# A change to a kernel

A Trainium2 kernel in Tile for eight cores. Each change is traced through the code before it is run; then its result is given, and at the end why.

## The inputs

From the reference program:

~~~python
kernel_name = 'mk_sandwich_d1_jaxref_r8_e8132b'
~~~

The reference program's inputs, by name, type and shape, before any split over the cores:

~~~text
L0_attn_hidden_states: bfloat16 [2, 512, 512]
L0_attn_in_proj_w: bfloat16 [18560, 512]
L0_attn_conv_w: bfloat16 [10240, 1, 4]
L0_attn_conv_b: bfloat16 [10240]
L0_attn_dt_bias: bfloat16 [128]
L0_attn_A_log: bfloat16 [128]
L0_attn_D: bfloat16 [128]
L0_attn_norm_w: bfloat16 [8192]
L0_attn_out_proj_w: bfloat16 [512, 8192]
L0_ffn_base_W: bfloat16 [512, 512]
L0_ffn_gate_W: bfloat16 [28, 512]
L0_ffn_lora_A: bfloat16 [28, 8, 512]
L0_ffn_lora_B: bfloat16 [28, 512, 8]
~~~

## The kernel

This version passes the check below.

~~~python
import concourse.bass as bass
import concourse.tile as tile
from concourse import mybir
ALL = ("core_a", "core_b", "hbm")
BF = mybir.dt.bfloat16
F32 = mybir.dt.float32
U32 = mybir.dt.uint32
AF = mybir.ActivationFunctionType
OP = mybir.AluOpType
GROUPS = [list(range(8))]
def input_shard_spec():
    return {
        "L0_attn_dt_bias": (ALL,),
        "L0_attn_A_log": (ALL,),
        "L0_attn_D": (ALL,),
        "L0_attn_norm_w": (ALL,),
        "L0_attn_out_proj_w": (None, ALL),
    }
def kernel(tc: tile.TileContext, ins: dict, outs: list) -> None:
    nc = tc.nc
    out = outs[0]
    x_in = ins["L0_attn_hidden_states"]
    W = ins["L0_attn_in_proj_w"]
    conv_w = ins["L0_attn_conv_w"]
    conv_b = ins["L0_attn_conv_b"]
    V, S, G, T, Y = nc.vector, nc.scalar, nc.gpsimd, nc.tensor, nc.sync
    EPS = 1e-5
    PE_CONV = {7, 8, 9}
    ET = mybir.EngineType
    RS512 = 512.0 ** -0.5
    with (
        tc.sbuf_pool(name="const", bufs=1) as cp,
        tc.sbuf_pool(name="work", bufs=2) as wp,
        tc.sbuf_pool(name="w1", bufs=1) as w1,
        tc.sbuf_pool(name="w3", bufs=3) as w3,
        tc.psum_pool(name="psA", bufs=8) as psA,
        tc.manual_schedule(engines={ET.PE, ET.Activation, ET.DVE, ET.Pool}),
    ):
        pid = Y.partition_id()
        xt = [cp.tile([128, 4, 512], BF, name=f"xt{b}") for b in range(2)]
        def load_x(b, t0, n):
            S.dma_start(
                out=xt[b][:, t0 : t0 + n, :],
                in_=x_in[b, 128 * t0 : 128 * (t0 + n), :].rearrange("(t p) f -> p t f", p=128),
            )
        alog_bf = cp.tile([128, 16], BF, name="alog_bf")
        dtb_bf = cp.tile([128, 16], BF, name="dtb_bf")
        load_x(0, 0, 2)
        load_x(0, 2, 2)
        S.dma_start(out=alog_bf[:], in_=ins["L0_attn_A_log"][:].partition_broadcast(128))
        load_x(1, 0, 2)
        load_x(1, 2, 2)
        S.dma_start(out=dtb_bf[:], in_=ins["L0_attn_dt_bias"][:].partition_broadcast(128))
        WTdt = cp.tile([128, 4, 16], BF, name="WTdt")
        WTbc = cp.tile([128, 4, 256], BF, name="WTbc")
        WTx = cp.tile([128, 4, 1024], BF, name="WTx")
        WTg = cp.tile([128, 4, 1024], BF, name="WTg")
        def load_wg(q):
            Y.dma_start_transpose(
                out=WTg[:, :, 256 * q : 256 * q + 256],
                in_=W[bass.ds(pid * 1024 + 256 * q, 256), :],
            )
        load_wg(0)
        load_wg(1)
        load_wg(2)
        load_wg(3)
        Y.dma_start_transpose(out=WTbc[:, :, 0:128], in_=W[bass.ds(pid * 128 + 16384, 128), :])
        Y.dma_start_transpose(out=WTbc[:, :, 128:256], in_=W[bass.ds(pid * 128 + 17408, 128), :])
        Y.dma_start_transpose(out=WTdt[:], in_=W[bass.ds(pid * 16 + 18432, 16), :])
        cw_bf = cp.tile([128, 10, 4], BF, name="cw_bf")
        cb_bf = cp.tile([128, 10], BF, name="cb_bf")
        Y.dma_start(out=cw_bf[:, 8, :], in_=conv_w[bass.ds(pid * 128 + 8192, 128), 0, :])
        Y.dma_start(out=cw_bf[:, 9, :], in_=conv_w[bass.ds(pid * 128 + 9216, 128), 0, :])
        Y.dma_start(
            out=cw_bf[:, 0:8, :],
            in_=conv_w[bass.ds(pid * 1024, 1024), 0, :].rearrange("(c p) k -> p c k", p=128),
        )
        with nc.allow_non_contiguous_dma(reason="small per-channel vectors"):
            Y.dma_start(out=cb_bf[:, 8:9], in_=conv_b[bass.ds(pid * 128 + 8192, 128)].unsqueeze(1))
            Y.dma_start(out=cb_bf[:, 9:10], in_=conv_b[bass.ds(pid * 128 + 9216, 128)].unsqueeze(1))
            Y.dma_start(
                out=cb_bf[:, 0:8],
                in_=conv_b[bass.ds(pid * 1024, 1024)].rearrange("(c p) -> p c", p=128),
            )
        for q in range(4):
            Y.dma_start_transpose(
                out=WTx[:, :, 256 * q : 256 * q + 256],
                in_=W[bass.ds(pid * 1024 + (8192 + 256 * q), 256), :],
            )
        ones = cp.tile([128, 128], BF, name="ones")
        ident = cp.tile([128, 128], BF, name="ident")
        Um = cp.tile([128, 128], BF, name="Um")
        SL = cp.tile([128, 128], BF, name="SL")
        V.memset(ones[:], 1.0)
        mhalf = cp.tile([128, 4], F32, name="mhalf")
        V.memset(mhalf[:], -0.5)
        one_c = cp.tile([128, 1], F32, name="one_c")
        V.memset(one_c[:], 1.0)
        G.affine_select(out=ident[:], in_=ones[:], pattern=[[1, 128]], base=0, channel_multiplier=-1,
                        compare_op=OP.is_equal, fill=0.0)
        def rpow(dst, ms_ap, eps):
            p, n = dst.shape[0], dst.shape[1]
            tmp = wp.tile([128, 4], F32, name="rs_tmp", tag="rs_tmp")
            G.tensor_scalar(out=tmp[:p, 0:n], in0=ms_ap, scalar1=eps, scalar2=None, op0=OP.add)
            G.tensor_tensor(out=dst, in0=tmp[:p, 0:n], in1=mhalf[:p, 0:n], op=OP.pow)
        xT = [cp.tile([128, 4, 512], BF, name=f"xT{b}") for b in range(2)]
        ln_mv, ln_rs = {}, {}
        def ln_stats(b, g):
            mv = cp.tile([128, 2, 2], F32, name=f"ln_mv{b}{g}")
            rs = cp.tile([128, 2], F32, name=f"ln_rs{b}{g}")
            for u in range(2):
                st = wp.tile([128, 6], F32, name="ln_st", tag="ln_st")
                V.bn_stats(out=st[:], in_=xt[b][:, 2 * g + u, :])
                V.bn_aggr(out=mv[:, u, :], in_=st[:])
            rpow(rs[:], mv[:, :, 1], EPS)
            ln_mv[b, g], ln_rs[b, g] = mv, rs
        def ln_apply(b, t, dve_evac=False):
            mv, rs, u = ln_mv[b, t // 2], ln_rs[b, t // 2], t % 2
            xh = wp.tile([128, 512], BF, name="xh", tag="xh")
            V.tensor_scalar(out=xh[:], in0=xt[b][:, t, :], scalar1=mv[:, u, 0:1], scalar2=rs[:, u : u + 1],
                            op0=OP.subtract, op1=OP.mult)
            ps = psA.tile([128, 4, 128], BF, name="ps_xT", tag="A")
            for k in range(4):
                T.transpose(ps[:, k, :], xh[:, 128 * k : 128 * k + 128], ident[:])
            if dve_evac:
                V.tensor_copy(out=xT[b][:, :, 128 * t : 128 * t + 128], in_=ps[:])
            else:
                S.activation(xT[b][:, :, 128 * t : 128 * t + 128], ps[:], AF.Copy)
        cw = cp.tile([128, 10, 4], F32, name="cw")
        cb = cp.tile([128, 10], F32, name="cb")
        dtb = cp.tile([128, 16], F32, name="dtb")
        negA = cp.tile([128, 16], F32, name="negA")
        D_f = cp.tile([128, 8], F32, name="D_f")
        nw = cp.tile([128, 8], F32, name="nw")
        D_bf = cp.tile([128, 8], BF, name="D_bf")
        nw_bf = cp.tile([128, 8], BF, name="nw_bf")
        diag = {}
        for ct in sorted(PE_CONV):
            diag[ct] = cp.tile([128, 4, 128], BF, name=f"diag{ct}")
        def make_diag(ct):
            G.affine_select(out=diag[ct][:], in_=cw[:, ct, :].unsqueeze(2).to_broadcast([128, 4, 128]),
                            pattern=[[0, 4], [1, 128]], base=0, channel_multiplier=-1, compare_op=OP.is_equal, fill=0.0)
        z = w1.tile([128, 8, 16], F32, name="dt_z")
        nz = w1.tile([128, 8, 16], F32, name="dt_nz")
        dtl = w1.tile([128, 8, 16], F32, name="dt_l")
        dt = cp.tile([128, 8, 16], F32, name="dt")
        dtA = cp.tile([128, 8, 16], BF, name="dtA")
        ea = cp.tile([128, 3, 8, 16], F32, name="ea")
        wd = cp.tile([128, 8, 16], F32, name="wd")
        def dt_mm():
            ps = psA.tile([128, 8, 16], F32, name="ps_dt", tag="A")
            for b in range(2):
                for t in range(4):
                    for k in range(4):
                        T.matmul(ps[:, 4 * b + t, :], lhsT=xT[b][:, k, 128 * t : 128 * t + 128], rhs=WTdt[:, k, :],
                                 start=(k == 0), stop=(k == 3))
            V.tensor_tensor(out=z[:], in0=ps[:], in1=dtb[:].unsqueeze(1).to_broadcast([128, 8, 16]), op=OP.add)
            V.scalar_tensor_tensor(out=nz[:], in0=z[:], scalar=-1.0, in1=z[:], op0=OP.mult, op1=OP.min)
        def dt_softplus():
            S.activation(nz[:], nz[:], AF.Exp)
            S.activation(dtl[:], nz[:], AF.Ln, bias=one_c[:])
        def dt_decay():
            V.scalar_tensor_tensor(out=dt[:], in0=z[:], scalar=0.0, in1=dtl[:], op0=OP.max, op1=OP.add)
            V.tensor_tensor(out=dtA[:], in0=dt[:], in1=negA[:].unsqueeze(1).to_broadcast([128, 8, 16]), op=OP.mult)
        def dt_cs():
            ps2 = psA.tile([128, 3, 128], F32, name="ps_cs", tag="A")
            for i, m in enumerate((Um, ones, SL)):
                T.matmul(ps2[:, i, :], lhsT=m[:], rhs=dtA[:].rearrange("p a b -> p (a b)"), start=True, stop=True)
            S.activation(ea[:].rearrange("p a b c -> p a (b c)"), ps2[:], AF.Exp)
            V.tensor_tensor(out=wd[:], in0=ea[:, 2, :, :], in1=dt[:], op=OP.mult)
        xcm = [cp.tile([128, 10, 512], BF, name=f"xcm{b}") for b in range(2)]
        xtok = [cp.tile([128, 4, 1024], BF, name=f"xtok{b}") for b in range(2)]
        btok = [cp.tile([128, 4, 128], BF, name=f"btok{b}") for b in range(2)]
        NX = 3
        xraw = [cp.tile([128, 4 + 512], BF, name=f"xraw{i}") for i in range(NX)]
        for i in range(NX):
            V.memset(xraw[i][:, 0:4], 0.0)
        cnt = [0]
        pend = []
        def flush(n=0):
            while len(pend) > n:
                pend.pop(0)()
        def x_done(b, ct):
            if ct < 8:
                Y.dma_start_transpose(out=xtok[b][:, :, 128 * ct : 128 * ct + 128], in_=xcm[b][:, ct, :])
            elif ct == 8:
                Y.dma_start_transpose(out=btok[b][:], in_=xcm[b][:, 8, :])
        def proj_ct(b, ct, dve_first=False, dve_evac=False):
            ps = psA.tile([128, 512], F32, name="ps_x", tag="A")
            for k in range(4):
                w = WTx[:, k, 128 * ct : 128 * ct + 128] if ct < 8 else WTbc[:, k, 128 * (ct - 8) : 128 * (ct - 7)]
                T.matmul(ps[:], lhsT=w, rhs=xT[b][:, k, :], start=(k == 0), stop=(k == 3))
            if ct in PE_CONV:
                xr = xraw[cnt[0] % NX]
                cnt[0] += 1
                if dve_evac:
                    V.tensor_copy(out=xr[:, 4:], in_=ps[:])
                else:
                    S.activation(xr[:, 4:], ps[:], AF.Copy)
                def second():
                    ps2 = psA.tile([128, 512], F32, name="ps_c", tag="A")
                    for k in range(4):
                        T.matmul(ps2[:], lhsT=diag[ct][:, k, :], rhs=xr[:, 1 + k : 513 + k], start=(k == 0),
                                 stop=(k == 3))
                    S.activation(xcm[b][:, ct, :], ps2[:], AF.Silu, bias=cb[:, ct : ct + 1])
                    x_done(b, ct)
            else:
                acc = w3.tile([128, 512], F32, name="cacc", tag="cacc")
                if dve_first:
                    V.tensor_scalar(out=acc[:], in0=ps[:], scalar1=cw[:, ct, 3:4], scalar2=cb[:, ct : ct + 1],
                                    op0=OP.mult, op1=OP.add)
                else:
                    S.activation(acc[:], ps[:], AF.Identity, bias=cb[:, ct : ct + 1], scale=cw[:, ct, 3:4])
                for k in (2, 1, 0):
                    s = 3 - k
                    V.scalar_tensor_tensor(out=acc[:, s:], in0=ps[:, : 512 - s], scalar=cw[:, ct, k : k + 1],
                                           in1=acc[:, s:], op0=OP.mult, op1=OP.add)
                def second():
                    S.activation(xcm[b][:, ct, :], acc[:], AF.Silu)
                    x_done(b, ct)
            pend.append(second)
        gt = [cp.tile([128, 4, 1024], BF, name=f"gt{b}") for b in range(2)]
        def proj_gate(b, t, h):
            ps = psA.tile([128, 512], F32, name="ps_g", tag="A")
            for k in range(4):
                T.matmul(ps[:], lhsT=xT[b][:, k, 128 * t : 128 * t + 128], rhs=WTg[:, k, 512 * h : 512 * h + 512],
                         start=(k == 0), stop=(k == 3))
            S.activation(gt[b][:, t, 512 * h : 512 * h + 512], ps[:], AF.Silu)
        diagD = cp.tile([128, 8, 128], BF, name="diagD")
        WoT = cp.tile([128, 8, 512], BF, name="WoT")
        part = xT
        Rt, xdt, GTmt, Mt, yst, vt, vTt, rrt, zt, dect, state, Lt = ({} for _ in range(12))
        bt = lambda i: (i // 4, i % 4)
        def make_R(i):
            b, t = bt(i)
            Rt[i] = w3.tile([128, 16, 128], BF, name="R", tag="R")
            G.affine_select(out=Rt[i][:], in_=dtA[:, i, :].unsqueeze(2).to_broadcast([128, 16, 128]),
                            pattern=[[0, 16], [1, 128]], base=0, channel_multiplier=-1, compare_op=OP.is_ge, fill=0.0)
        def xv(i):
            b, t = bt(i)
            return xtok[b][:, t, :].rearrange("p (h d) -> p h d", d=64)
        def make_xd(i, eng):
            xdt[i] = w3.tile([128, 16, 64], BF, name="xd", tag="xd")
            eng.tensor_tensor(out=xdt[i][:], in0=xv(i), in1=wd[:, i, :].unsqueeze(2).to_broadcast([128, 16, 64]),
                              op=OP.mult)
        def make_xs(i, eng):
            eng.tensor_tensor(out=xv(i), in0=xv(i), in1=dt[:, i, :].unsqueeze(2).to_broadcast([128, 16, 64]),
                              op=OP.mult)
        def make_dec(i):
            b, t = bt(i)
            if t in (1, 2):
                dect[i] = w1.tile([128, 1024], BF, name="dec", tag="dec")
                for h in range(2):
                    hs = slice(512 * h, 512 * h + 512)
                    G.tensor_tensor(out=dect[i][:, hs].rearrange("p (h d) -> p h d", d=64),
                                    in0=state[i - 1][:, hs].rearrange("p (h d) -> p h d", d=64),
                                    in1=ea[:, 1, i, 8 * h : 8 * h + 8].unsqueeze(2).to_broadcast([128, 8, 64]),
                                    op=OP.mult)
        def do_GT(i):
            b, t = bt(i)
            tok = slice(128 * t, 128 * t + 128)
            ps = psA.tile([128, 128], F32, name="ps_G", tag="A")
            T.matmul(ps[:], lhsT=xcm[b][:, 8, tok], rhs=xcm[b][:, 9, tok], start=True, stop=True)
            GTmt[i] = wp.tile([128, 128], BF, name="GTm", tag="GTm")
            V.tensor_tensor(out=GTmt[i][:], in0=ps[:], in1=Um[:], op=OP.mult)
            Mt[i] = wp.tile([128, 16, 128], BF, name="M", tag="M")
        def do_L(i, q):
            ps = psA.tile([128, 4, 128], F32, name="ps_L", tag="A")
            T.matmul(ps[:], lhsT=SL[:], rhs=Rt[i][:, 4 * q : 4 * q + 4, :], start=True, stop=True)
            Lt[i, q] = ps
        def do_E(i, q):
            ps = Lt[i, q]
            Lt[i, q] = w3.tile([128, 4, 128], BF, name="L", tag="L")
            S.activation(Lt[i, q][:], ps[:], AF.Exp)
        def do_M(i, q):
            V.tensor_tensor(out=Mt[i][:, 4 * q : 4 * q + 4, :], in0=Lt[i, q][:],
                            in1=GTmt[i][:].unsqueeze(1).to_broadcast([128, 4, 128]), op=OP.mult)
        pso_t = {}
        def do_o(i, h):
            b, t = bt(i)
            if t == 0:
                return
            tok = slice(128 * t, 128 * t + 128)
            ps = psA.tile([128, 8, 64], F32, name="ps_o", tag="A")
            T.matmul(ps[:], lhsT=xcm[b][:, 9, tok], rhs=state[i - 1][:, 512 * h : 512 * h + 512], start=True, stop=True)
            pso_t[i, h] = ps
        def do_ysc(i, h):
            b, t = bt(i)
            if t == 0:
                return
            if h == 0:
                yst[i] = w1.tile([128, 1024], BF, name="ysc", tag="ysc")
            V.tensor_tensor(out=yst[i][:, 512 * h : 512 * h + 512].rearrange("p (h d) -> p h d", d=64),
                            in0=pso_t[i, h][:],
                            in1=ea[:, 0, i, 8 * h : 8 * h + 8].unsqueeze(2).to_broadcast([128, 8, 64]), op=OP.mult)
        pss_t = {}
        def do_s(i, h):
            b, t = bt(i)
            if t == 3:
                return
            ps = psA.tile([128, 512], F32, name="ps_s", tag="A")
            T.matmul(ps[:], lhsT=btok[b][:, t, :], rhs=xdt[i][:, 8 * h : 8 * h + 8, :], start=True, stop=True)
            pss_t[i, h] = ps
        def do_Sn(i, h):
            b, t = bt(i)
            if t == 3:
                return
            if h == 0:
                state[i] = wp.tile([128, 1024], BF, name="Sn", tag="Sn")
            hs = slice(512 * h, 512 * h + 512)
            if t > 0:
                V.tensor_tensor(out=state[i][:, hs], in0=pss_t[i, h][:], in1=dect[i][:, hs], op=OP.add)
            else:
                V.tensor_copy(out=state[i][:, hs], in_=pss_t[i, h][:])
        psy_t = {}
        def do_y(i, h):
            b, t = bt(i)
            tok = slice(128 * t, 128 * t + 128)
            ps = psA.tile([128, 512], F32, name="ps_y", tag="A")
            for c in range(4):
                ct = 4 * h + c
                T.matmul(ps[:, 128 * c : 128 * c + 128], lhsT=xcm[b][:, ct, tok], rhs=diagD[:, ct, :],
                         start=(c == 0), stop=False, skip_group_check=True)
            if t > 0:
                T.matmul(ps[:], lhsT=ident[:], rhs=yst[i][:, 512 * h : 512 * h + 512], start=False, stop=False,
                         skip_group_check=True)
            for hh in range(8):
                hd = 8 * h + hh
                T.matmul(ps[:, 64 * hh : 64 * hh + 64], lhsT=Mt[i][:, hd, :], rhs=xv(i)[:, hd, :],
                         start=False, stop=(hh == 7), skip_group_check=True)
            psy_t[i, h] = ps
        def do_v(i, h):
            b, t = bt(i)
            if h == 0:
                vt[i] = wp.tile([128, 1024], BF, name="v", tag="v")
            V.tensor_tensor(out=vt[i][:, 512 * h : 512 * h + 512], in0=psy_t[i, h][:],
                            in1=gt[b][:, t, 512 * h : 512 * h + 512], op=OP.mult)
        pst_t = {}
        def do_T(i):
            ps = psA.tile([128, 8, 128], BF, name="ps_t", tag="A")
            for c in range(8):
                T.transpose(ps[:, c, :], vt[i][:, 128 * c : 128 * c + 128], ident[:])
            pst_t[i] = ps
            vTt[i] = wp.tile([128, 8, 128], BF, name="vT", tag="vT")
        def do_evac(i, split=False):
            if split:
                S.activation(vTt[i][:, 0:4, :], pst_t[i][:, 0:4, :], AF.Copy)
                V.tensor_copy(out=vTt[i][:, 4:8, :], in_=pst_t[i][:, 4:8, :])
            else:
                S.activation(vTt[i][:], pst_t[i][:], AF.Copy)
        ss_t = {}
        def do_sq(i):
            ss_t[i] = wp.tile([128, 1], F32, name="ss", tag="ss")
            sq = w1.tile([128, 1024], BF, name="sq", tag="sq")
            S.activation(sq[:], vt[i][:], AF.Square, scale=1.0 / 32.0, accum_out=ss_t[i][:])
        def do_rr(i):
            rrt[i] = wp.tile([128, 1], F32, name="rr", tag="rr")
            rpow(rrt[i][:], ss_t[i][:], EPS)
        def do_out(i, half):
            if half == 0:
                zt[i] = psA.tile([128, 512], F32, name="ps_z", tag="A")
            for c in range(4 * half, 4 * half + 4):
                T.matmul(zt[i][:], lhsT=vTt[i][:, c, :], rhs=WoT[:, c, :], start=(c == 0), stop=(c == 7))
        def do_part(i):
            b, t = bt(i)
            S.activation(part[b][:, t, :], zt[i][:], AF.Copy, scale=rrt[i][:])
        baseT = cp.tile([128, 4, 512], BF, name="baseT")
        GAT = cp.tile([128, 4, 256], BF, name="GAT")
        gw = cp.tile([28, 512], BF, name="gw")
        lb = cp.tile([128, 4, 224], BF, name="lb")
        lbT = cp.tile([112, 2, 512], BF, name="lbT")
        xown = cp.tile([64, 2, 512], BF, name="xown")
        xoc = cp.tile([64, 2, 512], BF, name="xoc")
        iota_u = cp.tile([128, 28], mybir.dt.int32, name="iota_u")
        iota_f = cp.tile([128, 28], F32, name="iota_f")
        def ffn_loads():
            Y.dma_start_transpose(out=baseT[:], in_=ins["L0_ffn_base_W"][:, :])
            Y.dma_start_transpose(out=GAT[:, :, 0:224], in_=ins["L0_ffn_lora_A"][:, :, :].rearrange("e r d -> (e r) d"))
            Y.dma_start(out=gw[:], in_=ins["L0_ffn_gate_W"][:, :])
            lbv = ins["L0_ffn_lora_B"][:, :, :].rearrange("e (c p) r -> p c e r", p=128)
            for c in range(4):
                Y.dma_start(out=lb[:, c, :].rearrange("p (e r) -> p e r", r=8), in_=lbv[:, c, :, :])
            for b in range(2):
                for t in range(4):
                    Y.dma_start(out=xown[16 * t : 16 * t + 16, b, :],
                                in_=x_in[b, bass.ds(pid * 16 + 128 * t, 16), :])
        wsum = cp.tile([128, 16], F32, name="wsum")
        bsum = cp.tile([128, 4], F32, name="bsum")
        def scale_wo(ct):
            S.activation(WoT[:, ct, :], WoT[:, ct, :], AF.Copy, scale=nw[:, ct : ct + 1],
                         accum_out=wsum[:, ct : ct + 1])
        def center_wo():
            G.tensor_scalar(out=wsum[:, 8:16], in0=wsum[:, 0:8], scalar1=1.0 / 512.0, scalar2=None, op0=OP.mult)
            for ct in range(8):
                V.tensor_scalar(out=WoT[:, ct, :], in0=WoT[:, ct, :], scalar1=wsum[:, 8 + ct : 9 + ct],
                                scalar2=None, op0=OP.subtract)
        lbs = {}
        def ffn_prep_t():
            ps = psA.tile([128, 4, 32], BF, name="ps_gw", tag="A")
            for k in range(4):
                T.transpose(ps[:, k, 0:28], gw[:, 128 * k : 128 * k + 128], ident[:28, :28])
            V.tensor_copy(out=GAT[:, :, 224:252], in_=ps[:, :, 0:28])
            for j in range(2):
                ps = psA.tile([128, 4, 128], BF, name="ps_lb", tag="A")
                for c in range(4):
                    T.transpose(ps[:112, c, :], lb[:, c, 112 * j : 112 * j + 112], ident[:])
                sm = wp.tile([112, 1], F32, name="lbs", tag="lbs")
                S.activation(lbT[:, j, :], ps[:112].rearrange("p c o -> p (c o)"), AF.Copy, accum_out=sm[:])
                lbs[j] = sm
        def ffn_prep_c():
            for j in range(2):
                sm = lbs[j]
                V.tensor_scalar(out=sm[:], in0=sm[:], scalar1=1.0 / 512.0, scalar2=None, op0=OP.mult)
                V.tensor_scalar(out=lbT[:, j, :], in0=lbT[:, j, :], scalar1=sm[:], scalar2=None, op0=OP.subtract)
        def ffn_prep_b():
            for k in range(4):
                V.tensor_scalar(out=baseT[:, k, :], in0=baseT[:, k, :], scalar1=1.0, scalar2=0.0, op0=OP.mult,
                                op1=OP.add, accum_out=bsum[:, k : k + 1])
            V.tensor_scalar(out=bsum[:], in0=bsum[:], scalar1=1.0 / 512.0, scalar2=None, op0=OP.mult)
            for k in range(4):
                V.tensor_scalar(out=baseT[:, k, :], in0=baseT[:, k, :], scalar1=bsum[:, k : k + 1], scalar2=None,
                                op0=OP.subtract)
        def xown_prep():
            G.iota(iota_u[:], pattern=[[1, 28]], base=0, channel_multiplier=0)
            V.tensor_copy(out=iota_f[:], in_=iota_u[:])
            for b in range(2):
                st = wp.tile([64, 6], F32, name="xo_st", tag="xo_st")
                mv = wp.tile([64, 2], F32, name="xo_mv", tag="xo_mv")
                V.bn_stats(out=st[:], in_=xown[:, b, :])
                V.bn_aggr(out=mv[:], in_=st[:])
                V.tensor_scalar(out=xoc[:, b, :], in0=xown[:, b, :], scalar1=mv[:, 0:1], scalar2=None, op0=OP.subtract)
        red = [cp.tile([64, 512], BF, name=f"red{b}") for b in range(2)]
        fin = [cp.tile([64, 512], BF, name=f"fin{b}") for b in range(2)]
        every = xt
        def reduce_scatter(b):
            with tc.collective(replica_groups=GROUPS, shared_outs=[red[b][:]], shared_ins=[part[b][:]], sems=1) as cc:
                (recv,) = cc.sems
                inc = cc.remote_dma_broadcast_einops(red[b][:], part[b][:], remote_sem=recv,
                                                     reduce="R (S q) t f -> S (t q) f", op=OP.add)
                cc.wait_inc(recv, inc, acquire=[red[b][:]], acquire_for_writing=[part[b][:]])
        def gather(b):
            with tc.collective(replica_groups=GROUPS, shared_outs=[every[b][:]], sems=1) as cc:
                (recv,) = cc.sems
                inc = cc.remote_dma_broadcast_einops(every[b][:], fin[b][:], remote_sem=recv,
                                                     repeat="R (t q) f -> S (R q) t f", sizes={"q": 16})
                cc.wait_inc(recv, inc, acquire=[every[b][:]])
            Y.dma_start(out=out[b, :, :].rearrange("(t p) f -> p t f", p=128), in_=every[b][:])
        class Tail:
            def __init__(self, b):
                self.b = b
                self.w = {n: cp.tile([64, 1], F32, name=f"{n}_{b}") for n in
                          ("ms1", "rs1", "ms2", "rs2", "e3", "ms3", "s3", "df", "ex", "p0")}
            def sqacc(self, src, dst):
                j = w1.tile([128, 1024], BF, name="sq", tag="sq")
                S.activation(j[:64, 0:512], src, AF.Square, scale=RS512, accum_out=dst)
            def s1(self):
                w, b = self.w, self.b
                self.sqacc(red[b][:], w["ms1"][:])
                rpow(w["rs1"][:], w["ms1"][:], EPS)
            def s2(self):
                w, b = self.w, self.b
                self.x1c = w1.tile([64, 512], BF, name="x1c", tag="x1c")
                V.scalar_tensor_tensor(out=self.x1c[:], in0=red[b][:], scalar=w["rs1"][:], in1=xoc[:, b, :],
                                       op0=OP.mult, op1=OP.add)
                ps = psA.tile([128, 4, 64], BF, name="ps_x2", tag="A")
                for k in range(4):
                    T.transpose(ps[:, k, :], self.x1c[:, 128 * k : 128 * k + 128], ident[:64, :64])
                self.x2T = wp.tile([128, 4, 64], BF, name="x2T", tag="x2T")
                V.tensor_copy(out=self.x2T[:], in_=ps[:])
                self.sqacc(self.x1c[:], w["ms2"][:])
                rpow(w["rs2"][:], w["ms2"][:], EPS)
                G.tensor_scalar(out=w["e3"][:], in0=w["ms2"][:], scalar1=EPS, scalar2=EPS, op0=OP.add, op1=OP.mult)
            def s3(self):
                self.psg = psA.tile([64, 32], F32, name="ps_lg", tag="A")
                for k in range(4):
                    T.matmul(self.psg[:, 0:28], lhsT=self.x2T[:, k, :], rhs=GAT[:, k, 224:252], start=(k == 0),
                             stop=(k == 3))
                self.psr = psA.tile([64, 224], F32, name="ps_r", tag="A")
                for k in range(4):
                    T.matmul(self.psr[:], lhsT=self.x2T[:, k, :], rhs=GAT[:, k, 0:224], start=(k == 0), stop=(k == 3))
                self.psb = psA.tile([64, 512], F32, name="ps_b", tag="A")
                for k in range(4):
                    T.matmul(self.psb[:], lhsT=self.x2T[:, k, :], rhs=baseT[:, k, :], start=(k == 0), stop=False)
            def s4(self):
                w, b = self.w, self.b
                lg = wp.tile([64, 28], F32, name="lg", tag="lg")
                V.tensor_copy(out=lg[:], in_=self.psg[:, 0:28])
                m8 = wp.tile([64, 8], F32, name="m8", tag="m8")
                V.max(out=m8[:], in_=lg[:])
                V.tensor_tensor(out=w["df"][:], in0=m8[:, 1:2], in1=m8[:, 0:1], op=OP.subtract)
                S.activation(w["ex"][:], w["df"][:], AF.Exp, scale=w["rs2"][:])
                i8 = wp.tile([64, 8], U32, name="i8", tag="i8")
                V.max_index(out=i8[:], in_max=m8[:], in_values=lg[:])
                if8 = wp.tile([64, 8], F32, name="if8", tag="if8")
                V.tensor_copy(out=if8[:], in_=i8[:])
                g1 = wp.tile([64, 28], F32, name="g1", tag="g1")
                V.tensor_scalar(out=g1[:], in0=iota_f[:64], scalar1=if8[:, 1:2], scalar2=w["ex"][:], op0=OP.is_equal,
                                op1=OP.mult)
                V.tensor_scalar(out=w["p0"][:], in0=w["ex"][:], scalar1=0.5, scalar2=0.5, op0=OP.mult, op1=OP.add)
                g0 = wp.tile([64, 28], F32, name="g0", tag="g0")
                V.scalar_tensor_tensor(out=g0[:], in0=iota_f[:64], scalar=if8[:, 0:1], in1=g1[:], op0=OP.is_equal,
                                       op1=OP.add)
                V.reciprocal(out=w["p0"][:], in_=w["p0"][:])
                hg = wp.tile([64, 224], BF, name="hg", tag="hg")
                V.scalar_tensor_tensor(out=hg[:].rearrange("p (e r) -> p e r", r=8),
                                       in0=self.psr[:].rearrange("p (e r) -> p e r", r=8), scalar=w["p0"][:],
                                       in1=g0[:].unsqueeze(2).to_broadcast([64, 28, 8]), op0=OP.mult, op1=OP.mult)
                self.hg = hg
                self.x1f = w1.tile([64, 512], F32, name="x1f", tag="x1f")
                V.scalar_tensor_tensor(out=self.x1f[:], in0=red[b][:], scalar=w["rs1"][:], in1=xown[:, b, :],
                                       op0=OP.mult, op1=OP.add)
            def s5(self):
                psh = psA.tile([112, 2, 64], BF, name="ps_h", tag="A")
                for j in range(2):
                    T.transpose(psh[:, j, :], self.hg[:, 112 * j : 112 * j + 112], ident[:64, :64])
                hT = wp.tile([112, 2, 64], BF, name="hT", tag="hT")
                V.tensor_copy(out=hT[:], in_=psh[:])
                self.hT = hT
            def s6(self):
                for j in range(2):
                    T.matmul(self.psb[:], lhsT=self.hT[:, j, :], rhs=lbT[:, j, :], start=False, stop=(j == 1))
                self.sqacc(self.psb[:], self.w["ms3"][:])
                rpow(self.w["s3"][:], self.w["ms3"][:], self.w["e3"][:])
            def s7(self):
                V.scalar_tensor_tensor(out=fin[self.b][:], in0=self.psb[:], scalar=self.w["s3"][:], in1=self.x1f[:],
                                       op0=OP.mult, op1=OP.add)
        eA = cp.tile([128, 16], F32, name="eA")
        warm = cp.tile([128, 512], BF, name="warm")
        V.memset(warm[:], 0.0)
        def keep_warm(n):
            ps = psA.tile([128, 512], F32, name="ps_w", tag="A")
            for _ in range(n):
                T.matmul(ps[:], lhsT=warm[:, 0:128], rhs=warm[:], start=True, stop=True)
        keep_warm(13)
        S.activation(eA[:], alog_bf[:], AF.Exp)
        ln_stats(0, 0)
        ln_stats(0, 1)
        ln_apply(0, 0)
        ln_apply(0, 1)
        ln_apply(0, 2)
        ln_apply(0, 3)
        G.affine_select(out=Um[:], in_=ones[:], pattern=[[1, 128]], base=0, channel_multiplier=-1,
                        compare_op=OP.is_ge, fill=0.0)
        G.affine_select(out=SL[:], in_=ones[:], pattern=[[-1, 128]], base=0, channel_multiplier=1,
                        compare_op=OP.is_gt, fill=0.0)
        proj_gate(0, 0, 0)
        proj_gate(0, 0, 1)
        ln_stats(1, 0)
        ln_stats(1, 1)
        proj_gate(0, 1, 0)
        proj_gate(0, 1, 1)
        for t in range(4):
            ln_apply(1, t)
        V.tensor_copy(out=dtb[:], in_=dtb_bf[:])
        V.tensor_scalar(out=negA[:], in0=eA[:], scalar1=-1.0, scalar2=None, op0=OP.mult)
        V.tensor_copy(out=cw[:], in_=cw_bf[:])
        V.tensor_copy(out=cb[:], in_=cb_bf[:])
        make_diag(8)
        make_diag(9)
        with nc.allow_non_contiguous_dma(reason="small per-channel vectors"):
            dv = ins["L0_attn_D"][:].rearrange("(c two) -> two c", two=2)
            G.dma_start(out=D_bf[0:64, :], in_=dv[0, :].partition_broadcast(64))
            G.dma_start(out=D_bf[64:128, :], in_=dv[1, :].partition_broadcast(64))
            G.dma_start(out=nw_bf[:], in_=ins["L0_attn_norm_w"][:].rearrange("(c p) -> p c", p=128))
        dt_mm()
        dt_softplus()
        proj_ct(0, 8, dve_evac=True)
        proj_ct(0, 9, dve_evac=True)
        dt_decay()
        proj_ct(0, 0, dve_first=True)
        dt_cs()
        flush(1)
        make_R(0)
        make_R(1)
        G.tensor_copy(out=nw[:], in_=nw_bf[:])
        G.tensor_copy(out=D_f[:], in_=D_bf[:])
        make_diag(7)
        gates = [(b, t, h) for b in range(2) for t in range(4) for h in range(2)][4:]
        seq = ("X01 P07 X02 g X03 g X04 g X05 g X06 g P18 X10 P19 X11 P17 X12 g X13 g X14 g X15 g X16 g g g").split()
        for item in seq:
            if item == "g":
                proj_gate(*gates.pop(0))
                continue
            b, ct = int(item[1]), int(item[2])
            proj_ct(b, ct)
            flush(1)
            if item == "X03":
                make_R(2)
                for c in range(8):
                    G.affine_select(out=diagD[:, c, :], in_=D_f[:, c : c + 1].to_broadcast([128, 128]),
                                    pattern=[[1, 128]], base=0, channel_multiplier=-1, compare_op=OP.is_equal,
                                    fill=0.0)
            if item == "X05":
                Y.dma_start_transpose(out=WoT[:], in_=ins["L0_attn_out_proj_w"][:, :])
                ffn_loads()
            if item == "P18":
                for i in range(3):
                    make_xd(i, G)
                    make_xs(i, G)
                make_xs(3, G)
            if item in ("X12", "X13", "X14", "X15"):
                scale_wo(2 * (ct - 2))
                scale_wo(2 * (ct - 2) + 1)
        flush(0)
        center_wo()
        tails = [Tail(0), Tail(1)]
        POOL = {0: [(make_R, 3), (make_xd, 4, G), (make_xs, 4, G)], 1: [(make_R, 4)], 2: [(make_R, 5)],
                3: [(make_xs, 5, G), (make_R, 6)], 4: [(make_R, 7), (make_xs, 6, G)], 5: [(make_xs, 7, G)]}
        do_GT(0)
        for q in range(4):
            do_L(0, q)
            do_E(0, q)
            if q < 2:
                do_M(0, q)
        for i in range(8):
            n = i + 1
            make_dec(i)
            if i > 0:
                do_evac(i - 1)
            do_M(i, 2)
            do_o(i, 0)
            do_o(i, 1)
            do_ysc(i, 0)
            do_ysc(i, 1)
            do_M(i, 3)
            if n < 8:
                do_GT(n)
                do_L(n, 0)
                do_E(n, 0)
            do_s(i, 0)
            do_s(i, 1)
            do_Sn(i, 0)
            do_Sn(i, 1)
            if n < 8:
                do_L(n, 1)
                do_E(n, 1)
                do_M(n, 0)
                do_M(n, 1)
            if i > 0:
                do_sq(i - 1)
                do_rr(i - 1)
            do_y(i, 0)
            do_v(i, 0)
            if i == 3:
                make_xd(5, V)
            if i == 4:
                make_xd(6, V)
            if i > 0:
                do_out(i - 1, 0)
            do_y(i, 1)
            do_v(i, 1)
            if i > 0:
                do_out(i - 1, 1)
                do_part(i - 1)
            if n < 8:
                for q in (2, 3):
                    do_L(n, q)
                    do_E(n, q)
            for f, *a in POOL.get(i, []):
                f(*a)
            do_T(i)
            if i == 2:
                ffn_prep_t()
                xown_prep()
            if i == 3:
                ffn_prep_c()
                ffn_prep_b()
            if i == 4:
                reduce_scatter(0)
            if i == 5:
                tails[0].s1()
            if i == 6:
                tails[0].s2()
                tails[0].s3()
        do_evac(7, split=True)
        do_sq(7)
        do_out(7, 0)
        do_out(7, 1)
        do_rr(7)
        do_part(7)
        reduce_scatter(1)
        tails[0].s4()
        tails[0].s5()
        tails[0].s6()
        tails[0].s7()
        gather(0)
        for st in ("s1", "s2", "s3", "s4", "s5", "s6", "s7"):
            getattr(tails[1], st)()
        gather(1)
~~~

## The check

Each version is built for the chip and then run in the instruction-level simulator with its race detector on. The run must end, and the outputs must be finite and agree with the reference within bounds. A version can fail by a data race, a semaphore race, a deadlock, NaN or inf, wrong values, a read of memory that it has not written, or a refusal by the build. The simulator fills memory that was never written with NaN and refuses most reads of bytes that still belong to an earlier tile. Tile gives a tile its slot at its first write; tiles of one tag take their slots in the order in which the code first writes them, while other ready work may be reordered; a deadlock over slots is found when the kernel is built. The race detector takes semaphore waits and drains, with what follows from them, as order. Queue order serves between TensorE's matmuls and transposes, except in the row-tile case below; on another engine it does not order a compute instruction's write after an earlier compute instruction's read, whatever the distance. It also counts as data races, when nothing orders them, two engines on one PSUM bank and 32-partition quadrant, reads included; two matmuls from different row tiles of one tiling mode into one bank and quadrant; and two Pool instructions in which different Q7 cores both read or both write the same 16 partitions, the cores being counted from each operand's start partition. A wait on an engine's compute instruction covers its earlier compute instructions. Most reads of SBUF or PSUM bytes last written under another tensor's name are refused, padding included.

## Change 1, to the kernel above

~~~diff
--- before.py
+++ after.py
@@ -577,13 +577,19 @@
         make_diag(7)
         gates = [(b, t, h) for b in range(2) for t in range(4) for h in range(2)][4:]
         seq = ("X01 P07 X02 g X03 g X04 g X05 g X06 g P18 X10 P19 X11 P17 X12 g X13 g X14 g X15 g X16 g g g").split()
+        nwo = [0]
         for item in seq:
             if item == "g":
                 proj_gate(*gates.pop(0))
                 continue
             b, ct = int(item[1]), int(item[2])
             proj_ct(b, ct)
-            flush(1)
+            flush(2)
+            if item == "X02":
+                Y.dma_start_transpose(out=WoT[:], in_=ins["L0_attn_out_proj_w"][:, :])
+            if item in ("X05", "X06", "P18", "X10", "P19", "X11", "P17", "X12"):
+                scale_wo(nwo[0])
+                nwo[0] += 1
             if item == "X03":
                 make_R(2)
                 for c in range(8):
@@ -591,16 +597,12 @@
                                     pattern=[[1, 128]], base=0, channel_multiplier=-1, compare_op=OP.is_equal,
                                     fill=0.0)
             if item == "X05":
-                Y.dma_start_transpose(out=WoT[:], in_=ins["L0_attn_out_proj_w"][:, :])
                 ffn_loads()
-            if item == "P18":
+            if item == "X10":
                 for i in range(3):
                     make_xd(i, G)
                     make_xs(i, G)
                 make_xs(3, G)
-            if item in ("X12", "X13", "X14", "X15"):
-                scale_wo(2 * (ct - 2))
-                scale_wo(2 * (ct - 2) + 1)
         flush(0)
         center_wo()
         tails = [Tail(0), Tail(1)]
~~~

### Trace

1. The diff, hunk by hunk.
 - `nwo = [0]`: a Python counter.
 - `flush(1)` to `flush(2)`: one more deferred `second()` stays pending. It touches `xraw` (3 hand-rotated tiles), tag `cacc` (3 slots), psA tag "A" (8 slots), `xcm`, `xtok` and `btok`.
 - The `WoT` transposing DMA moves from X05 to X02.
 - `scale_wo` moves from two calls each at X12 to X15 to one call at each of eight items. It touches `WoT`, `nw` and `wsum`.
 - `make_xd`/`make_xs` for chunks 0 to 3 move from P18 to X10. They touch tag `xd` (3 slots) and `xtok[0]`.

2. Pending list by hand. Before the loop, conv tiles (0,8), (0,9), (0,0) are appended and the unchanged `flush(1)` pops 08 and 09, leaving [00].
 - X01: [00,01], no pop. P07: pops 00. X02: pops 01. X03: pops 07. X04: pops 02. X05: pops 03. X06: pops 04.
 - P18: [05,06,18], pops 05. X10: pops 06. P19: pops 18. X11: pops 10. P17: pops 19. X12: pops 11. X13: pops 17. X14: pops 12. X15: pops 13. X16: pops 14.
 - `flush(0)` then pops 15 and 16, so every `second()` runs. Each closure holds its own call's `b`, `ct`, `acc` or `xr`, so later pops use the right tiles.

3. Does `cacc` need a fourth slot? X04 begins with accumulators 02 and 03 live, writes 04 into the third slot, then traces the Silu of 02. X05 writes its accumulator into 02's slot, after that Silu in ACT's trace order. At X12, pending [11,17] holds one accumulator. At X15, 13 and 14 are live and 15 is the third; 13's Silu is traced before X16 writes. Three slots suffice exactly: the release each new tile waits for lies earlier in the trace, with ACT, DVE, PE and Pool in `manual_schedule`. No slot cycle.

4. Is an `xraw` tile overwritten before its deferred matmuls are traced? `cnt` gives 08→0, 09→1, 07→2, 18→0, 19→1, 17→2. Tiles 08 and 09 were flushed before the loop, so P18 and P19 are safe. P17 rewrites tile 2, whose reader 07 was popped at X03. Columns `0:4` keep their zeros; the copies write `xr[:, 4:]`. The later reuse is a tracked write after read.

5. PSUM: the deferred conv takes `ps2` only inside `second()`, so waiting seconds hold no bank. `ps_x` is finished by the evacuation or the three DVE taps inside `proj_ct`, not by the deferred Silu. The eight-slot rotation waits only on readers traced earlier. Different live tiles do not share a bank, so no new collision pair appears.

6. Do `make_xd(0..2)` read complete data at the new place? `xv(i)` for i below 4 reads all 1024 columns of `xtok[0]`, written by `x_done(0, ct)` for ct 0 to 7. Keeping them at P18 would leave 06 unpopped. At X10 the pop of 06 comes from `flush(2)`, above `if item == "X10":`, and 07 went at X03. All eight transposes therefore precede the reads. The in-place `make_xs` follows each `make_xd`, and chunk 3's `make_xs(3, G)` also falls here. Tag `xd` takes exactly three tiles; chunk 4's comes later from `POOL[0]`, after `do_s(0, ...)` is traced.

7. `WoT`: the load is traced at X02, the first `scale_wo(0)` at X05. The list X05, X06, P18, X10, P19, X11, P17, X12 has eight members, each occurring once in `seq`, so indices 0 to 7 are each scaled once. `wsum[:, 0:8]` is complete before `center_wo()`. `nw` is written by `G.tensor_copy(out=nw[:], ...)` before the loop.

8. Could ACT stall on `WoT` for ever? `scale_wo(0)` waits for an SP transpose of an input. SP work traced before it, `xtok` transposes of 00 and 01, needs Silus traced before `scale_wo(0)`. The transpose itself depends on no later ACT work, so no cycle closes. The Trainium skill's DMA page says transposes on two streams in flight corrupt each other; every transposing DMA here, moved one included, goes through `Y`, one stream.

9. Operand legality is unchanged: `scale_wo` is the same ACT copy with scale pointer and accumulator, and the transpose has the same shapes. No tile is added, so space is unchanged. Later readers `do_out` (`WoT`) and `do_GT(0)` (`xcm[0]`) still follow `center_wo()` and `flush(0)`.

10. Weighing: the riskiest changes are the deeper queue against three `cacc` slots, closed by `flush(2)` immediately after each `proj_ct`, and the `xtok[0]` read, closed by the move to X10. No fault was found, so the forecast is that the version passes.

Verdict before the run: it passes the check (chance of passing: 93 in 100).

### Result

The version passed the check.

## Why change 1 passed

A near version read memory that it had not written, or went out of bounds:

~~~text
concourse.bass_interp.WorkerFailure: Worker process crashed during simulation: 1 (exit code 1), 2 (exit code 1), 3 (exit code 1), 4 (exit code 1), 5 (exit code 1), 6 (exit code 1), 7 (exit code 1), 8 (exit code 1)
Worker 1 raised RuntimeError: Attempt to read data for sbuf tensor xtok0_178 (id: 44) accessed memory that's partially uninitialized
(The other workers' errors are in this exception's `raised`, and on stderr.)
~~~

From that version to this one:

~~~diff
--- before.py
+++ after.py
@@ -599,5 +599,5 @@
             if item == "X05":
                 ffn_loads()
-            if item == "P18":
+            if item == "X10":
                 for i in range(3):
                     make_xd(i, G)
~~~

The rule comes from the code: a deferred `second()` issues the transpose that fills one 128-column block of `xtok`, so a reader of a whole chunk must be traced after that pop. `make_xd` and `make_xs` read all 1024 columns of `xtok[0][:, t, :]` through `xv(i)`, filled by conv tiles 0 to 7.

With `flush(2)` two closures stay pending. After P18 the queue goes from [05, 06, 18] to [06, 18], so `x_done(0, 6)` has not run and columns 768 to 895 are unwritten. At X10 the queue [06, 18, 10] pops 06; 07 left at X03. Moving the test to `if item == "X10":` therefore puts the reads after all eight transposes, and Tile makes them wait for the data.

The near version differs only in `if item == "P18":`. Its message calls `xtok0_178` "partially uninitialized", which fits one missing block of eight. The message names the tensor, not the reading instruction; the first `make_xd(0, G)` is the likely reader. With the earlier `flush(1)`, P18 left only [18], so 06 was already out.

The trace in hindsight. The forecast was right. Step 6 decided it: it traced the `xtok[0]` read and stated that staying at P18 "would leave 06 unpopped", which the near version's run bears out. Recounted, the pops of step 2, the three `cacc` slots of step 3, the `xraw` indices 0, 1, 2, 0, 1, 2 of step 4 and the eight `scale_wo` calls of step 7 all hold. Step 8 lists the `xtok` transposes before the moved load but omits the `btok` one of tile 08, already flushed; this leaves its conclusion intact. The pass settles the slot-cycle and `WoT` doubts for the build and simulator; on a chip they are not run.

To carry over. When a deferral queue like `flush` is made one deeper, list its contents at every later consumer and move each consumer past the item at which its last producer is popped.
